# Layer-2 GAT phase: completion signal of the gathered-row normalisation split into source and destination halves, with its waits on Pool and PE rescaled

A Trainium2 kernel in raw Bass, reviewed for correctness before it was run.

## The reference

~~~python
import numpy as np
import jax
import jax.numpy as jnp
def _softmax(x, axis=-1):
    return jax.nn.softmax(x, axis=axis)
def _gelu(x):
    return jax.nn.gelu(x, approximate=True)
def _silu(x):
    return jax.nn.silu(x)
def _sigmoid(x):
    return jax.nn.sigmoid(x)
def _layernorm(x, axis=-1, eps=1e-05):
    m = jnp.mean(x, axis=axis, keepdims=True)
    v = jnp.var(x, axis=axis, keepdims=True)
    return (x - m) / jnp.sqrt(v + eps)
def _scatter_add(tgt, idx, src, axis=0):
    return tgt.at[idx].add(src)
def _segment_sum(src, seg, n):
    return jax.ops.segment_sum(src, seg, n)
kernel_name = 'mk_gnn_resnorm_d4_gnn_r64_b25edf'
def setup_inputs(seed: int=0):
    np.random.seed(seed)
    _w = jnp.asarray
    def _rec_inputs():
        import jax
        import jax.numpy as jnp
        _gk = jax.random.key(seed)
        x = -0.0002117 + 1 * jax.random.normal(jax.random.fold_in(_gk, 1), (100000, 256), jnp.float32)
        src = jax.random.randint(jax.random.fold_in(_gk, 2), (25000,), 0, 100000, jnp.int32)
        dst = jax.random.randint(jax.random.fold_in(_gk, 3), (25000,), 0, 100000, jnp.int32)
        _o = jnp.argsort(dst, stable=True)
        src = src[_o]
        dst = dst[_o]
        edge_weight = jax.random.uniform(jax.random.fold_in(_gk, 13), (25000,), jnp.float32, 0.0, 1)
        return (x, src, dst, edge_weight)
    x, src, dst, edge_weight = _rec_inputs()
    def _L0_gnn_setup():
        import jax, jax.numpy as jnp
        import numpy as np
        N = 100000
        E = 12500
        IN = 256
        H = 8
        D = 32
        HD = H * D
        HID = 128
        NEG_SLOPE = 0.2
        def _gat(h, W_fc, attn_l, attn_r, bias, src, dst):
            feat = (h @ W_fc).reshape(N, H, D)
            el = jnp.sum(feat * attn_l, axis=-1)
            er = jnp.sum(feat * attn_r, axis=-1)
            e = jax.nn.leaky_relu(el[src] + er[dst], NEG_SLOPE)
            mx = jax.ops.segment_max(e, dst, num_segments=N)
            mx = jnp.where(jnp.isfinite(mx), mx, 0.0)
            ee = jnp.exp(e - mx[dst])
            denom = jax.ops.segment_sum(ee, dst, num_segments=N)
            alpha = ee / denom[dst]
            msg = feat[src] * alpha[:, :, None]
            rst = jax.ops.segment_sum(msg, dst, num_segments=N)
            rst = rst + bias.reshape(H, D)
            return jax.nn.elu(rst).reshape(N, HD)
        key = jax.random.key(seed)
        ks = jax.random.split(key, 10)
        h = jax.random.normal(ks[0], (N, IN), dtype=jnp.float32)
        src = jax.random.randint(ks[1], (E,), 0, N)
        dst = jax.random.randint(ks[2], (E,), 0, N)
        s = 0.05
        W_fc = jax.random.normal(ks[3], (IN, HD), dtype=jnp.float32) * s
        attn_l = jax.random.normal(ks[4], (H, D), dtype=jnp.float32) * s
        attn_r = jax.random.normal(ks[5], (H, D), dtype=jnp.float32) * s
        bias = jnp.zeros((HD,), dtype=jnp.float32)
        sem_W1 = jax.random.normal(ks[6], (HD, HID), dtype=jnp.float32) * s
        sem_b1 = jnp.zeros((HID,), dtype=jnp.float32)
        sem_W2 = jax.random.normal(ks[7], (HID, 1), dtype=jnp.float32) * s
        return {'h': h, 'W_fc': W_fc, 'attn_l': attn_l, 'attn_r': attn_r, 'bias': bias, 'sem_W1': sem_W1, 'sem_b1': sem_b1, 'sem_W2': sem_W2, 'src': src, 'dst': dst}
    _L0_gnn_all = _L0_gnn_setup()
    _L0_gnn_in = {k: v for k, v in _L0_gnn_all.items() if k in ('W_fc', 'attn_l', 'attn_r', 'bias', 'sem_W1', 'sem_b1', 'sem_W2')}
    del _L0_gnn_all
    def _L1_gnn_setup():
        import jax, jax.numpy as jnp
        import numpy as np
        N = 100000
        E = 50000
        D_IN = 256
        D_OUT = 256
        key = jax.random.key(seed)
        k_x, k_w, k_r, k_c, k_v = jax.random.split(key, 5)
        x = jax.random.normal(k_x, (N, D_IN), dtype=jnp.float32)
        W = jax.random.normal(k_w, (D_OUT, D_IN), dtype=jnp.float32) / np.sqrt(D_IN)
        edge_row = jax.random.randint(k_r, (E,), 0, N, dtype=jnp.int32)
        edge_col = jax.random.randint(k_c, (E,), 0, N, dtype=jnp.int32)
        edge_val = jax.random.uniform(k_v, (E,), dtype=jnp.float32)
        return {'x': x, 'W': W, 'edge_row': edge_row, 'edge_col': edge_col, 'edge_val': edge_val}
    _L1_gnn_all = _L1_gnn_setup()
    _L1_gnn_in = {k: v for k, v in _L1_gnn_all.items() if k in ('W',)}
    del _L1_gnn_all
    def _L2_gnn_setup():
        import jax, jax.numpy as jnp
        import numpy as np
        N_NODES = 50000
        N_EDGES = 12500
        IN_CH = 256
        HEADS = 8
        HEAD_DIM = 32
        NEG_SLOPE = 0.2
        LN_EPS = 1e-05
        SOFTMAX_EPS = 1e-16
        key = jax.random.key(seed)
        k1, k2, k3, k4 = jax.random.split(key, 4)
        x = jax.random.normal(k1, (N_NODES, IN_CH), dtype=jnp.float32)
        edge_index = jax.random.randint(k2, (2, N_EDGES), 0, N_NODES, dtype=jnp.int64)
        lin_w = jax.random.normal(k3, (IN_CH, HEADS * HEAD_DIM), dtype=jnp.float32) * (1.0 / np.sqrt(IN_CH))
        att = jax.random.normal(k4, (HEADS, 2 * HEAD_DIM), dtype=jnp.float32) * 0.1
        ln_w = jnp.ones((HEADS * HEAD_DIM,), dtype=jnp.float32)
        ln_b = jnp.zeros((HEADS * HEAD_DIM,), dtype=jnp.float32)
        return {'x': x, 'edge_index': edge_index, 'lin_w': lin_w, 'att': att, 'ln_w': ln_w, 'ln_b': ln_b}
    _L2_gnn_all = _L2_gnn_setup()
    _L2_gnn_in = {k: v for k, v in _L2_gnn_all.items() if k in ('lin_w', 'att', 'ln_w', 'ln_b')}
    del _L2_gnn_all
    def _L3_gnn_setup():
        import jax, jax.numpy as jnp
        import numpy as np
        N_NODES = 100000
        N_EDGES = 50000
        IN_FEATS = 256
        OUT_FEATS = 256
        key = jax.random.key(seed)
        k1, k2, k3, k4, k5, k6 = jax.random.split(key, 6)
        features = jax.random.normal(k1, (N_NODES, IN_FEATS), dtype=jnp.float32)
        edge_src = jax.random.randint(k2, (N_EDGES,), 0, N_NODES, dtype=jnp.int64)
        edge_dst = jnp.sort(jax.random.randint(k3, (N_EDGES,), 0, N_NODES, dtype=jnp.int64))
        edge_weight = jax.random.uniform(k4, (N_EDGES,), dtype=jnp.float32)
        bound = 1.0 / np.sqrt(IN_FEATS)
        W = jax.random.uniform(k5, (OUT_FEATS, IN_FEATS), dtype=jnp.float32, minval=-bound, maxval=bound)
        b = jax.random.uniform(k6, (OUT_FEATS,), dtype=jnp.float32, minval=-bound, maxval=bound)
        return {'features': features, 'edge_src': edge_src, 'edge_dst': edge_dst, 'edge_weight': edge_weight, 'W': W, 'b': b}
    _L3_gnn_all = _L3_gnn_setup()
    _L3_gnn_in = {k: v for k, v in _L3_gnn_all.items() if k in ('W', 'b')}
    del _L3_gnn_all
    return {'x': x, 'src': src, 'dst': dst, 'edge_weight': edge_weight, 'L0_gnn_W_fc': _L0_gnn_in['W_fc'], 'L0_gnn_attn_l': _L0_gnn_in['attn_l'], 'L0_gnn_attn_r': _L0_gnn_in['attn_r'], 'L0_gnn_bias': _L0_gnn_in['bias'], 'L0_gnn_sem_W1': _L0_gnn_in['sem_W1'], 'L0_gnn_sem_b1': _L0_gnn_in['sem_b1'], 'L0_gnn_sem_W2': _L0_gnn_in['sem_W2'], 'L1_gnn_W': _L1_gnn_in['W'], 'L2_gnn_lin_w': _L2_gnn_in['lin_w'], 'L2_gnn_att': _L2_gnn_in['att'], 'L2_gnn_ln_w': _L2_gnn_in['ln_w'], 'L2_gnn_ln_b': _L2_gnn_in['ln_b'], 'L3_gnn_W': _L3_gnn_in['W'], 'L3_gnn_b': _L3_gnn_in['b']}
def reference(x, src, dst, edge_weight, L0_gnn_W_fc, L0_gnn_attn_l, L0_gnn_attn_r, L0_gnn_bias, L0_gnn_sem_W1, L0_gnn_sem_b1, L0_gnn_sem_W2, L1_gnn_W, L2_gnn_lin_w, L2_gnn_att, L2_gnn_ln_w, L2_gnn_ln_b, L3_gnn_W, L3_gnn_b):
    import jax
    import jax.numpy as jnp
    def _L0_gnn_ref(h, W_fc, attn_l, attn_r, bias, sem_W1, sem_b1, sem_W2, src, dst):
        import jax, jax.numpy as jnp
        import numpy as np
        N = 100000
        E = 12500
        IN = 256
        H = 8
        D = 32
        HD = H * D
        HID = 128
        NEG_SLOPE = 0.2
        def _gat(h, W_fc, attn_l, attn_r, bias, src, dst):
            feat = (h @ W_fc).reshape(N, H, D)
            el = jnp.sum(feat * attn_l, axis=-1)
            er = jnp.sum(feat * attn_r, axis=-1)
            e = jax.nn.leaky_relu(el[src] + er[dst], NEG_SLOPE)
            mx = jax.ops.segment_max(e, dst, num_segments=N)
            mx = jnp.where(jnp.isfinite(mx), mx, 0.0)
            ee = jnp.exp(e - mx[dst])
            denom = jax.ops.segment_sum(ee, dst, num_segments=N)
            alpha = ee / denom[dst]
            msg = feat[src] * alpha[:, :, None]
            rst = jax.ops.segment_sum(msg, dst, num_segments=N)
            rst = rst + bias.reshape(H, D)
            return jax.nn.elu(rst).reshape(N, HD)
        out = _gat(h, W_fc, attn_l, attn_r, bias, src, dst)
        z = out[:, None, :]
        w = (jnp.tanh(z @ sem_W1 + sem_b1) @ sem_W2).mean(0)
        beta = jax.nn.softmax(w, axis=0)
        return jnp.sum(beta * z, axis=1)
    def _L1_gnn_ref(x, W, edge_row, edge_col, edge_val):
        import jax, jax.numpy as jnp
        import numpy as np
        N = 100000
        E = 50000
        D_IN = 256
        D_OUT = 256
        support = jnp.einsum('nd,od->no', x.astype(jnp.float32), W.astype(jnp.float32))
        gathered = edge_val.astype(jnp.float32)[:, None] * support[edge_col]
        out = jax.ops.segment_sum(gathered, edge_row, num_segments=N)
        return out
    def _L2_gnn_ref(x, edge_index, lin_w, att, ln_w, ln_b):
        import jax, jax.numpy as jnp
        import numpy as np
        N_NODES = 50000
        N_EDGES = 12500
        IN_CH = 256
        HEADS = 8
        HEAD_DIM = 32
        NEG_SLOPE = 0.2
        LN_EPS = 1e-05
        SOFTMAX_EPS = 1e-16
        N = x.shape[0]
        src, dst = (edge_index[0], edge_index[1])
        xp = (x @ lin_w).reshape(N, HEADS, HEAD_DIM)
        att_i, att_j = (att[:, :HEAD_DIM], att[:, HEAD_DIM:])
        a_i = jnp.einsum('nhc,hc->nh', xp, att_i)
        a_j = jnp.einsum('nhc,hc->nh', xp, att_j)
        alpha = a_i[dst] + a_j[src]
        alpha = jnp.where(alpha >= 0, alpha, NEG_SLOPE * alpha)
        amax = jax.ops.segment_max(alpha, dst, num_segments=N)
        amax = jnp.where(jnp.isfinite(amax), amax, 0.0)
        ex = jnp.exp(alpha - amax[dst])
        denom = jax.ops.segment_sum(ex, dst, num_segments=N)
        alpha = ex / (denom[dst] + SOFTMAX_EPS)
        msg = xp[src] * alpha[:, :, None]
        out = jax.ops.segment_sum(msg, dst, num_segments=N)
        out = out.reshape(N, HEADS * HEAD_DIM)
        mu = out.mean(axis=-1, keepdims=True)
        var = ((out - mu) ** 2).mean(axis=-1, keepdims=True)
        out = (out - mu) * jax.lax.rsqrt(var + LN_EPS) * ln_w + ln_b
        out = jax.nn.elu(out)
        return out + x
    def _L3_gnn_ref(features, edge_src, edge_dst, edge_weight, W, b):
        import jax, jax.numpy as jnp
        import numpy as np
        N_NODES = 100000
        N_EDGES = 50000
        IN_FEATS = 256
        OUT_FEATS = 256
        msgs = features[edge_src] * edge_weight[:, None]
        agg = jax.ops.segment_sum(msgs, edge_dst, num_segments=N_NODES, indices_are_sorted=True)
        return jnp.einsum('ni,oi->no', agg, W) + b
    edge_index = jnp.stack([src, dst])
    x = _layernorm(x + _L0_gnn_ref(x, L0_gnn_W_fc, L0_gnn_attn_l, L0_gnn_attn_r, L0_gnn_bias, L0_gnn_sem_W1, L0_gnn_sem_b1, L0_gnn_sem_W2, src, dst), axis=-1)
    x = _layernorm(x + _L1_gnn_ref(x, L1_gnn_W, src, dst, edge_weight), axis=-1)
    x = _layernorm(x + _L2_gnn_ref(x, edge_index, L2_gnn_lin_w, L2_gnn_att, L2_gnn_ln_w, L2_gnn_ln_b), axis=-1)
    x = _layernorm(x + _L3_gnn_ref(x, src, dst, edge_weight, L3_gnn_W, L3_gnn_b), axis=-1)
    return x
_drawn_inputs = setup_inputs
def setup_inputs(seed=0):
    import zlib
    import numpy as np
    out = dict(_drawn_inputs(seed))
    spreads = {'L0_gnn_bias': (0.0, 0.1),
     'L0_gnn_sem_b1': (0.0, 0.1),
     'L2_gnn_ln_w': (1.0, 0.2),
     'L2_gnn_ln_b': (0.0, 0.1)}
    factors = {'L0_gnn_attn_l': 6.726, 'L0_gnn_attn_r': 8.0, 'L2_gnn_att': 5.087}
    for name, (base, spread) in spreads.items():
        noise = np.random.default_rng([zlib.crc32(name.encode()), seed]).standard_normal(out[name].shape)
        drawn = base * np.exp(spread * noise) if base else spread * noise
        out[name] = jnp.asarray(drawn.astype(out[name].dtype))
    for name, factor in factors.items():
        out[name] = (out[name] * factor).astype(out[name].dtype)
    return out
~~~

## The kernel before

This version passed the check below.

Parts that the change does not touch are left out, as marked.

~~~python
from contextlib import ExitStack
import numpy as np
import concourse.bass as bass
from concourse import mybir
F32 = mybir.dt.float32
I32 = mybir.dt.int32
ALU = mybir.AluOpType
ACT = mybir.ActivationFunctionType
AX = mybir.AxisListType
N, E, F = 100000, 25000, 256
H, D = 8, 32
P = 128
KC = F // P
U = 4
GE = U * P
G = -(-E // GE)
EP = G * GE
T = EP // P
R = 16
NB = P * R
NF = N // NB
W = F + 1
DUMP = N + 8
NT = DUMP + GE
FAR = float(1 << 20)
NONE = 65536.0
LOW = -1.0e30
LN_EPS = 1e-5
SOFTMAX_EPS = 1e-16
class Sems:
    def __init__(self, nc, ctx, tag):
        self.nc, self.ctx, self.tag, self.all = nc, ctx, tag, []
    def __call__(self, name):
        self.all.append(self.ctx.enter_context(self.nc.semaphore(f"{name}_{self.tag}")))
# ... lines 35 to 62 left out
HEAD = 3
TURNS = (G - 1 - HEAD - 2) // 2
# ... lines 65 to 85 left out
def build(nc, x, pair_idx, dst_lin, dst_prev, dst_cols, dst_next, w_cols, src_rev, src_rev_rows, dst_rev, dst_next_rev,
          w_rev, pos_rev, dump_col, ident_in, heads_in, later_in, w_fc, lin_w, w1t, w3t, attn_l, attn_r, att,
          bias_row, bias_cols, ln_w, ln_b, b3, out):
    node_table = nc.dram_tensor("node_table", [NT, W], F32, kind="Internal").ap()
    gat1_rows = nc.dram_tensor("gat1_rows", [EP, W], F32, kind="Internal").ap()
    gat2_rows = nc.dram_tensor("gat2_rows", [EP, W], F32, kind="Internal").ap()
    run_same = nc.dram_tensor("run_same", [1, EP], F32, kind="Internal").ap()
    run_pen = nc.dram_tensor("run_pen", [1, EP], F32, kind="Internal").ap()
    whole = ExitStack()
    with whole:
        def keep(name, shape, dt=F32):
            return whole.enter_context(nc.sbuf_tensor(name, shape, dt))
# ... lines 98 to 124 left out
def setup(nc, m):
    with ExitStack() as ctx:
        sb = lambda name, shape, dt=F32: ctx.enter_context(nc.sbuf_tensor(name, shape, dt))
# ... lines 128 to 146 left out
        ps_row = ctx.enter_context(nc.psum_tensor("ps_row", [1, P], F32))
        ps_col = ctx.enter_context(nc.psum_tensor("ps_col", [P, 1], F32))
# ... lines 149 to 237 left out
        sem.clear()
def norm_chain(nc, c, st, wk, half, n, rs, done):
    g = nc.gpsimd
    me, cve, mo, cvo = st[:, 0:n, 1], st[:, 0:n, 2], st[:, 0:n, 4], st[:, 0:n, 5]
    d, cv, s = wk[:, 0, 0:n], wk[:, 1, 0:n], wk[:, 2, 0:n]
    c.do(g.tensor_tensor(d, me, mo, ALU.subtract))
# ... lines 244 to 249 left out
    c.then(g.tensor_tensor(wk[:, 4, 0:n], wk[:, 4, 0:n], wk[:, 3, 0:n], ALU.add))
    c.then(g.tensor_tensor(rs[:, 0, 0:n], wk[:, 4, 0:n], half[:, 0:n], ALU.pow))
    g.tensor_tensor(rs[:, 1, 0:n], wk[:, 5, 0:n], rs[:, 0, 0:n], ALU.mult).then_inc(done, 1)
def gat_phase(nc, m, name, layer):
    two = layer == 2
    RW = W if two else F
    ends = m["node_table"][0:N, :] if two else m["x"]
    kept = m["gat2_rows"] if two else m["gat1_rows"]
    ident, heads, wgt = m["ident"], m["heads"], m["weights"][name]
    a_src, a_dst = m["att_src"][name], m["att_dst"][name]
    with ExitStack() as ctx:
        sb = lambda n, shape, dt=F32: ctx.enter_context(nc.sbuf_tensor(f"{n}_{layer}", shape, dt))
        pb = lambda n, shape: ctx.enter_context(nc.psum_tensor(f"{n}_{layer}", shape, F32))
        sem = Sems(nc, ctx, layer)
        two_of = lambda n, shape, dt=F32: [sb(f"{n}{i}", shape, dt) for i in range(2)]
        two_sems = lambda n: [sem(f"{n}{i}") for i in range(2)]
        idx = two_of("idx", [P, 2 * U], I32)
        pen = two_of("pen", [H, GE])
        raw = two_of("raw", [P, 2 * U, RW])
        rows = two_of("rows", [P, 2 * U, F]) if two else raw
        srcT = sb("srcT", [P, KC, GE])
        dstT = [sb("dstT", [P, KC, GE])] * 2 if two else two_of("dstT", [P, KC, GE])
        logit = sb("logit", [P, U * H])
        leaky = sb("leaky", [P, U * H])
        top = sb("top", [H, GE + 1])
        before_top = sb("before_top", [H, GE])
        diff = sb("diff", [H, 2, GE])
        probs = sb("probs", [H, 2, GE])
        den = sb("den", [H, GE + 1])
        rdenT = sb("rdenT", [P, U, H])
        wide = sb("wide", [P, U, F])
        pcopy = sb("pcopy", [P, KC, GE])
        msg = sb("msg", [P, KC, GE])
        agg = sb("agg", [P, KC, GE])
        carry = sb("carry", [P, KC])
        yT = sb("yT", [P, KC, GE])
        if two:
            yrow = sb("yrow", [P, U, F])
            y2row = sb("y2row", [P, U, F])
            erow = sb("erow", [P, U, F])
        else:
            yb = sb("yb", [P, KC, GE])
            eT = sb("eT", [P, KC, GE])
        kept_rows = two_of("kept_rows", [P, U, W])
        st_f, st_t, st_u = sb("st_f", [P, 2 * U, 6]), sb("st_t", [P, U, 6]), sb("st_u", [P, U, 6])
        rs_f, rs_t, rs_u = sb("rs_f", [P, 2, 2 * U]), sb("rs_t", [P, 2, U]), sb("rs_u", [P, 2, U])
        wk, half = sb("wk", [P, 6, R]), sb("half", [P, R])
        xb = two_of("xb", [P, R, RW])
        ob = two_of("ob", [P, R, W if not two else F])
        st_d = [sb(f"st_d{k}", [P, R, 6]) for k in range(3 if two else 1)]
        rs_d = [sb(f"rs_d{k}", [P, 2, R]) for k in range(3 if two else 1)]
        turn = pb("turn", [P, KC, GE])
        ps_heads = turn[0:H, 0, :]
        ps_logit = turn[:, 1, 0:U * H]
        ps_den = turn[:, 1, 2 * U * H:3 * U * H]
        feat = pb("feat", [P, KC, GE])
        bcast = [pb(f"bcast{c}", [P, GE]) for c in range(KC)]
        back = pb("back", [P, U, F])
        idx_in, pen_in, got, kept_out, x_in, o_out = (
            two_sems(n) for n in ("idx_in", "pen_in", "got", "kept_out", "x_in", "o_out"))
        marked, released = sem("marked"), sem("released")
        turned, copied, logits_done, logits_turned, leaky_ready, feats_done = (
            sem(n) for n in ("turned", "copied", "logits_done", "logits_turned", "leaky_ready", "feats_done"))
        wide_ready, pen_read, diffs_ready, exps_ready, dens_ready, dens_turned, rden_ready = (
            sem(n) for n in ("wide_ready", "pen_read", "diffs_ready", "exps_ready", "dens_ready", "dens_turned", "rden_ready"))
        spread, p_copied, msgs_done, scans_done, scaled, biased, negs, exps, y_ready, turned_back = (
            sem(n) for n in ("spread", "p_copied", "msgs_done", "scans_done", "scaled", "biased", "negs", "exps",
                             "y_ready", "turned_back"))
        t_stats, t_scalars, t_normed = sem("t_stats"), sem("t_scalars"), sem("t_normed")
        f_stats, f_scalars, rows_normed = sem("f_stats"), sem("f_scalars"), sem("rows_normed")
        affine, o_neg, o_exp, y2_done, u_stats, u_scalars, u_normed = (
            sem(n) for n in ("affine", "o_neg", "o_exp", "y2_done", "u_stats", "u_scalars", "u_normed"))
        x_lifted, x_added, v_added, x_scaled, d_normed = (
            sem(n) for n in ("x_lifted", "x_added", "v_added", "x_scaled", "d_normed"))
        d_stats = [sem(f"d_stats{k}") for k in range(3 if two else 1)]
        d_scalars = [sem(f"d_scalars{k}") for k in range(3 if two else 1)]
        vec_m, vec_t, vec_d, pool_n = sem("vec_m"), sem("vec_t"), sem("vec_d"), sem("pool_n")
        done = u_normed if two else t_normed
        row_of = lambda t, n: t[:, :].unsqueeze(1).to_broadcast([P, n, F])
        with nc.Block() as block:
            @block.gpsimd
            def _(pool):
                bound = pool.to_reg(N - 1)
                c = Steps(pool, pool_n)
                nc.gpsimd.memset(half[:, :], -0.5).then_inc(released, 1)
                pool.wait_ge(released, 1)
                def gathers(r, js):
                    if js[0] == 0:
                        pool.wait_ge(idx_in[r.b], (r.n + 1) * 16)
                        if r.past(2):
                            pool.wait_ge(rows_normed if two else turned, (r.g - 1) * (1 if two else 2))
                    pool.sem_inc(released, 1)
                    for j in js:
                        nc.gpsimd.indirect_dma_start(
                            raw[r.b][:, j, :], None, ends, bass.IndirectOffsetOnAxis(ap=idx[r.b][:, j:j + 1], axis=0),
                            bounds_check=bound, oob_is_err=False).then_inc(got[r.b], 16)
                def norm(r, st, n, rs, stats, used, scalars):
                    pool.wait_ge(stats, r.g + 1)
                    if r.past(1):
                        pool.wait_ge(used, r.g)
                    norm_chain(nc, c, st, wk, half, n, rs, scalars)
                    pool.wait_ge(scalars, r.g + 1)
                def add_row(r, plus, ready, value):
                    n = R if two else R // 2
                    pool.wait_ge(ready, value)
                    if r.past(2):
                        pool.wait_ge(o_out[r.b], r.n * 16)
                    nc.gpsimd.tensor_tensor(ob[r.b][:, 0:n, 0:F], xb[r.b][:, 0:n, 0:F], row_of(plus, n), ALU.add).then_inc(x_added, 1)
                def body(r):
                    c.start(r)
                    if two:
                        if r.has(2):
                            gathers(r.at(2), range(U, 2 * U))
                        if r.has(0):
                            norm(r, st_d[0], R, rs_d[0], d_stats[0], x_lifted, d_scalars[0])
                        if r.has(-2):
                            norm(r.at(-2), st_d[2], R, rs_d[2], d_stats[2], d_normed, d_scalars[2])
                        if r.has(-1):
                            norm(r.at(-1), st_u, U, rs_u, u_stats, u_normed, u_scalars)
                            add_row(r.at(-1), m["b3_b"], x_scaled, r.g)
                        if r.has(3):
                            gathers(r.at(3), range(U))
                        if r.has(0):
                            norm(r, st_d[1], R, rs_d[1], d_stats[1], x_scaled, d_scalars[1])
                            norm(r, st_t, U, rs_t, t_stats, t_normed, t_scalars)
                        if r.has(2):
                            norm(r.at(2), st_f, 2 * U, rs_f, f_stats, rows_normed, f_scalars)
                    else:
                        if r.has(2):
                            gathers(r.at(2), range(2 * U))
                        if r.has(-1):
                            norm(r.at(-1), st_d[0], R, rs_d[0], d_stats[0], d_normed, d_scalars[0])
                            norm(r.at(-1), st_t, U, rs_t, t_stats, t_normed, t_scalars)
                        if r.has(0):
                            add_row(r, m["elu_bias"], x_in[r.b], (r.n + 1) * 16)
                    c.end()
                first = Round(0, 0, 0)
                for r in (first, first.at(1)):
                    gathers(r, range(2 * U))
                if two:
                    for r in (first, first.at(1)):
                        c.start(Round(0, 0, 0))
                        norm(r, st_f, 2 * U, rs_f, f_stats, rows_normed, f_scalars)
                        c.end()
                    gathers(first.at(2), range(U))
                rounds(pool, body, 2 if two else 1)
            @block.sync
            def _(sp):
                def load_edges(r):
                    if r.past(2):
                        sp.wait_ge(got[r.b], r.n * 2 * U * 16)
                    sp.dma_start(idx[r.b][:, :], m["pair_idx"][bass.ds(r.g, 1), :, :].rearrange("a p n -> (a p) n")
                                 ).then_inc(idx_in[r.b], 16)
                def load_pen(r):
                    if r.past(2):
                        sp.wait_ge(pen_read, r.g - 1)
                    sp.dma_start(pen[r.b][:, :], m["run_pen"][0:1, bass.ds(r.g * GE, GE)].partition_broadcast(H)
                                 ).then_inc(pen_in[r.b], 16)
                def load_nodes(r):
                    if r.past(2):
                        sp.wait_ge(x_added, r.g - 1)
                        if not two:
                            sp.wait_ge(v_added, r.g - 1)
                    src = m["node_table"] if two else m["x"]
                    sp.dma_start(xb[r.b][:, :, :], src[bass.ds(block_rows(r), NB), :].rearrange("(p r) n -> p r n", p=P)
                                 ).then_inc(x_in[r.b], 16)
                def store(r):
                    dst = m["out"] if two else m["node_table"]
                    sp.wait_ge(d_normed, r.g + 1)
                    if r.static and r.g == G - 1:
                        sp.wait_ge(o_out[1 - r.b], (r.n + r.b) * 16)
                    sp.dma_start(dst[bass.ds(block_rows(r), NB), :].rearrange("(p r) n -> p r n", p=P), ob[r.b][:, :, :]
                                 ).then_inc(o_out[r.b], 16)
                def store_rows(r):
                    sp.wait_ge(done, r.g + 1)
                    sp.dma_start(kept[bass.ds(r.g * GE, GE), :].rearrange("(u p) n -> p u n", p=P), kept_rows[r.b][:, :, :]
                                 ).then_inc(kept_out[r.b], 16)
                def body(r):
                    if r.has(3):
                        load_edges(r.at(3))
                    if r.has(2):
                        load_pen(r.at(2))
                    if not two and r.has(1):
                        load_nodes(r.at(1))
                    if r.has(-1):
                        store_rows(r.at(-1))
                    if two and r.has(1):
                        load_nodes(r.at(1))
                    if r.has(-2 if two else -1):
                        store(r.at(-2 if two else -1))
                first = Round(0, 0, 0)
                load_edges(first)
                load_edges(first.at(1))
                load_pen(first)
                load_pen(first.at(1))
                load_nodes(first)
                load_edges(first.at(2))
                sp.wait_ge(marked, 1)
                rounds(sp, body, 2 if two else 1)
                for b in range(2):
                    sp.wait_ge(kept_out[b], (G + 1 - b) // 2 * 16)
                    sp.wait_ge(o_out[b], (G + 1 - b) // 2 * 16)
            @block.tensor
            def _(pe):
                def turn_side(r, side):
                    if side == 0:
                        if two:
                            pe.wait_ge(rows_normed, r.g + 1)
                        else:
                            pe.wait_ge(got[r.b], (r.n + 1) * 2 * U * 16)
                        if r.past(1):
                            pe.wait_ge(diffs_ready, r.g)
                            pe.wait_ge(rden_ready, r.g)
                    else:
                        pe.wait_ge(copied, r.g * 2 + 1)
                    for c in range(KC):
                        for u in range(U):
                            t = nc.tensor.transpose(turn[:, c, u * P:(u + 1) * P],
                                                    rows[r.b][:, side * U + u, c * P:(c + 1) * P], ident[:, :])
                    t.then_inc(turned, 1)
                def logits(r):
                    pe.wait_ge(copied, r.g * 2 + 2)
                    for u in range(U):
                        for k in range(2 * KC):
                            s = k < KC
                            t = nc.tensor.matmul(ps_logit[:, u * H:(u + 1) * H],
                                                 (srcT if s else dstT[r.b])[:, k % KC, u * P:(u + 1) * P],
                                                 (a_src if s else a_dst)[:, k % KC, :], start=(k == 0), stop=(k == 2 * KC - 1))
                    t.then_inc(logits_done, 1)
                def turn_logits(r):
                    pe.wait_ge(leaky_ready, r.g + 1)
                    for u in range(U):
                        t = nc.tensor.matmul(ps_heads[:, u * P:(u + 1) * P], leaky[:, u * H:(u + 1) * H], ident[:, :],
                                             start=True, stop=True)
                    t.then_inc(logits_turned, 1)
                def features(r):
                    if r.past(1):
                        pe.wait_ge(msgs_done, r.g * 2)
                    for c in range(KC):
                        for k in range(KC):
                            t = nc.tensor.matmul(feat[:, c, :], wgt[:, k, c * P:(c + 1) * P], srcT[:, k, :],
                                                 start=(k == 0), stop=(k == KC - 1))
                    t.then_inc(feats_done, 1)
                def spread_probs(r):
                    pe.wait_ge(exps_ready, r.g + 1)
                    for c in range(KC):
                        if r.past(1):
                            pe.wait_ge(scaled, r.g * 2 - 1 + c)
                        nc.tensor.matmul(bcast[c][:, :], heads[:, c, :], probs[:, 1, :], start=True, stop=True).then_inc(spread, 1)
                def spread_decays(r):
                    for c in range(KC):
                        pe.wait_ge(p_copied, r.g * 2 + c + 1)
                        nc.tensor.matmul(bcast[c][:, :], heads[:, c, :], probs[:, 0, :], start=True, stop=True).then_inc(spread, 1)
                def turn_sums(r):
                    pe.wait_ge(dens_ready, r.g + 1)
                    for u in range(U):
                        t = nc.tensor.matmul(ps_den[:, u * H:(u + 1) * H], den[:, 1 + u * P:1 + (u + 1) * P], ident[0:H, 0:H],
                                             start=True, stop=True)
                    t.then_inc(dens_turned, 1)
                def spread_rden(r):
                    pe.wait_ge(wide_ready, r.g + 1)
                    for c in range(KC):
                        pe.wait_ge(scans_done, r.g * 2 + c + 1)
                        for u in range(U):
                            t = nc.tensor.matmul(bcast[c][:, u * P:(u + 1) * P], wide[:, u, c * P:(c + 1) * P], ident[:, :],
                                                 start=True, stop=True)
                        t.then_inc(spread, 1)
                def turn_back(r):
                    if two:
                        pe.wait_ge(scaled, r.g * 2 + 2)
                    else:
                        pe.wait_ge(y_ready, r.g + 1)
                    if r.past(1):
                        pe.wait_ge(t_normed, r.g)
                    for u in range(U):
                        for c in range(KC):
                            t = nc.tensor.transpose(back[:, u, c * P:(c + 1) * P], yT[:, c, u * P:(u + 1) * P], ident[:, :])
                    t.then_inc(turned_back, 1)
                def body(r):
                    if r.has(0):
                        spread_probs(r)
                    if not two and r.has(-1):
                        turn_back(r.at(-1))
                    if two:
                        spread_decays(r)
                        spread_rden(r)
                        turn_back(r)
                        if r.has(1):
                            turn_side(r.at(1), 0)
                            turn_side(r.at(1), 1)
                            logits(r.at(1))
                            turn_logits(r.at(1))
                            features(r.at(1))
                            turn_sums(r.at(1))
                    else:
                        if r.has(1):
                            turn_side(r.at(1), 0)
                        if r.has(0):
                            spread_decays(r)
                        if r.has(1):
                            turn_side(r.at(1), 1)
                        if r.has(0):
                            spread_rden(r)
                        if r.has(1):
                            logits(r.at(1))
                            turn_logits(r.at(1))
                            features(r.at(1))
                            turn_sums(r.at(1))
                first = Round(0, 0, 0)
                turn_side(first, 0)
                turn_side(first, 1)
                logits(first)
                turn_logits(first)
                features(first)
                turn_sums(first)
                rounds(pe, body, 0 if two else 1)
            @block.scalar
            def _(act):
                nc.scalar.preload_act_table_set("natural_log_exp_and_others")
                def norm_rows(r):
                    act.wait_ge(f_scalars, r.g + 1)
                    if r.past(1):
                        act.wait_ge(turned, r.g * 2)
                    if r.past(2):
                        act.wait_ge(y2_done, r.g - 1)
                    for j in range(2 * U):
                        t = nc.scalar.activation(rows[r.b][:, j, :], raw[r.b][:, j, 0:F], ACT.Identity,
                                                 bias=rs_f[:, 1, j:j + 1], scale=rs_f[:, 0, j:j + 1])
                    t.then_inc(rows_normed, 1)
                def copy_side(r, side):
                    act.wait_ge(turned, r.g * 2 + 1 + side)
                    if side == 0 and r.past(1):
                        act.wait_ge(feats_done, r.g)
                    if side == 1 and r.past(2) and not two:
                        act.wait_ge(y_ready, r.g - 1)
                    nc.scalar.activation((dstT[r.b] if side else srcT)[:, :, :], turn[:, :, :], ACT.Copy).then_inc(copied, 1)
                def probabilities(r):
                    act.wait_ge(diffs_ready, r.g + 1)
                    if r.past(1):
                        act.wait_ge(spread, r.g * 6 - 2)
                        act.wait_ge(dens_ready, r.g)
                    nc.scalar.activation(probs[:, :, :], diff[:, :, :], ACT.Exp).then_inc(exps_ready, 1)
                def copy_probs(r):
                    for c in range(KC):
                        act.wait_ge(spread, r.g * 6 + c + 1)
                        if r.past(1):
                            act.wait_ge(msgs_done, r.g * 2)
                        nc.scalar.activation(pcopy[:, c, :], bcast[c][:, :], ACT.Copy).then_inc(p_copied, 1)
                def widen(r):
                    act.wait_ge(rden_ready, r.g + 1)
                    if r.past(1):
                        act.wait_ge(spread, r.g * 6)
                    nc.scalar.activation(wide[:, :, :].rearrange("p u (h c) -> p (u h) c", c=D),
                                         rdenT[:, :, :].rearrange("p u h -> p (u h)").unsqueeze(2).to_broadcast([P, U * H, D]),
                                         ACT.Copy).then_inc(wide_ready, 1)
                def elu_parts(r):
                    for c in range(KC):
                        act.wait_ge(scaled, r.g * 2 + c + 1)
                        if r.past(1):
                            act.wait_ge(y_ready, r.g)
                        nc.scalar.activation(yb[:, c, :], agg[:, c, :], ACT.Identity,
                                             bias=m["biasT"][:, c:c + 1]).then_inc(biased, 1)
                    act.wait_ge(biased, r.g * 2 + 2)
                    nc.scalar.activation(eT[:, :, :], yb[:, :, :], ACT.Relu, scale=-1.0).then_inc(negs, 1)
                    act.wait_ge(negs, r.g + 1)
                    nc.scalar.activation(eT[:, :, :], eT[:, :, :], ACT.Exp, scale=-1.0).then_inc(exps, 1)
                def norm_back(r):
                    act.wait_ge(t_scalars, r.g + 1)
                    if r.past(2) and not two:
                        act.wait_ge(kept_out[r.b], r.n * 16)
                    if two and r.past(1):
                        act.wait_ge(y2_done, r.g)
                    goal = yrow if two else kept_rows[r.b]
                    for u in range(U):
                        t = nc.scalar.activation(goal[:, u, 0:F], back[:, u, :], ACT.Identity,
                                                 bias=rs_t[:, 1, u:u + 1], scale=rs_t[:, 0, u:u + 1])
                    t.then_inc(t_normed, 1)
                def elu_rows(r):
                    act.wait_ge(affine, r.g + 1)
                    nc.scalar.activation(erow[:, :, :], yrow[:, :, :], ACT.Relu, scale=-1.0).then_inc(o_neg, 1)
                    act.wait_ge(o_neg, r.g + 1)
                    nc.scalar.activation(erow[:, :, :], erow[:, :, :], ACT.Exp, scale=-1.0).then_inc(o_exp, 1)
                def norm_kept(r):
                    act.wait_ge(u_scalars, r.g + 1)
                    if r.past(2):
                        act.wait_ge(kept_out[r.b], r.n * 16)
                    for u in range(U):
                        t = nc.scalar.activation(kept_rows[r.b][:, u, 0:F], y2row[:, u, :], ACT.Identity,
                                                 bias=rs_u[:, 1, u:u + 1], scale=rs_u[:, 0, u:u + 1])
                    t.then_inc(u_normed, 1)
                def scale_nodes(r, js):
                    act.wait_ge(d_scalars[1], r.g + 1)
                    for j in js:
                        t = nc.scalar.activation(xb[r.b][:, j, 0:F], xb[r.b][:, j, 0:F], ACT.Copy,
                                                 scale=rs_d[1][:, 0, j:j + 1])
                    if js[-1] == R - 1:
                        t.then_inc(x_scaled, 1)
                def norm_nodes(r, js):
                    act.wait_ge(d_scalars[2 if two else 0], r.g + 1)
                    rs = rs_d[2 if two else 0]
                    for j in js:
                        t = nc.scalar.activation(ob[r.b][:, j, 0:F], ob[r.b][:, j, 0:F], ACT.Identity,
                                                 bias=rs[:, 1, j:j + 1], scale=rs[:, 0, j:j + 1])
                    if js[-1] == R - 1:
                        t.then_inc(d_normed, 1)
                part = range(R // 2), range(R // 2, R)
                def body(r):
                    if two and r.has(-1):
                        norm_back(r.at(-1))
                    if r.has(0):
                        copy_probs(r)
                    if two:
                        if r.has(0):
                            widen(r)
                        if r.has(-1):
                            scale_nodes(r.at(-1), part[0])
                            elu_rows(r.at(-1))
                            scale_nodes(r.at(-1), part[1])
                        if r.has(1):
# ... lines 669 to 703 left out
            def _(v):
# ... lines 705 to 713 left out
                v.wait_ge(marked, 1)
                def stats(r, st, src, n, ready, read, first=0, last=True):
                    if r.past(1):
                        v.wait_ge(read, r.g)
                    for j in range(first, n):
                        t = nc.vector.bn_stats(st[:, j, :], src[:, j, 0:F])
                    if last:
                        t.then_inc(ready, 1)
# ... lines 722 to 789 left out
                def residual(r):
# ... lines 791 to 798 left out
                    v.wait_ge(y2_done, r.g + 1)
                    stats(r, st_u, y2row, U, u_stats, u_scalars)
                def lift_nodes(r):
                    v.wait_ge(d_scalars[0], r.g + 1)
# ... lines 803 to 808 left out
                    v.wait_ge(x_lifted, r.g + 1)
                    stats(r, st_d[1], xb[r.b], R, d_stats[1], d_scalars[1])
                def back_stats(r):
                    v.wait_ge(turned_back, r.g + 1)
                    stats(r, st_t, back, U, t_stats, t_scalars)
                def add_rows(r):
                    v.wait_ge(x_in[r.b], (r.n + 1) * 16)
# ... lines 816 to 819 left out
                def end_stats(r, last):
                    k = 2 if two else 0
                    v.wait_ge(x_added, r.g + 1)
                    if not two:
                        v.wait_ge(v_added, r.g + 1)
                    stats(r, st_d[k], ob[r.b], R if last else R // 2, d_stats[k], d_scalars[k], R // 2 if last else 0, last)
                def front_stats(r):
                    v.wait_ge(got[r.b], (r.n + 1) * 2 * U * 16)
                    stats(r, st_f, raw[r.b], 2 * U, f_stats, f_scalars)
                def body(r):
                    for c in (cm, ct, cd):
                        c.start(r)
                    if two:
                        if r.has(0):
                            v.wait_ge(x_in[r.b], (r.n + 1) * 16)
                            stats(r, st_d[0], xb[r.b], R // 2, d_stats[0], x_lifted, 0, False)
                            inverse(r)
                            stats(r, st_d[0], xb[r.b], R, d_stats[0], x_lifted, R // 2)
                            messages(r)
                            scans(r)
# ... lines 840 to 899 left out
def scatter_phase(nc, m, kept, table, tag):
    B = 4
# ... lines 902 to 909 left out
    with ExitStack() as ctx:
        sb = lambda n, shape, dt=F32: ctx.enter_context(nc.sbuf_tensor(f"{n}_{tag}", shape, dt))
# ... lines 912 to 949 left out
def add_phase(nc, m):
    ident, w1t = m["ident"], m["weights"]["w1t"]
    with ExitStack() as ctx:
        sb = lambda n, shape, dt=F32: ctx.enter_context(nc.sbuf_tensor(f"{n}_add", shape, dt))
        pb = lambda n, shape: ctx.enter_context(nc.psum_tensor(f"{n}_add", shape, F32))
# ... lines 955 to 1121 left out
def last_phase(nc, m):
    ident, w3t = m["ident"], m["weights"]["w3t"]
    with ExitStack() as ctx:
        sb = lambda n, shape, dt=F32: ctx.enter_context(nc.sbuf_tensor(f"{n}_last", shape, dt))
        pb = lambda n, shape: ctx.enter_context(nc.psum_tensor(f"{n}_last", shape, F32))
# ... lines 1127 to 1150 left out
        ends_stats, ends_scalars, y2_stats, y2_scalars = (
            sem(n) for n in ("ends_stats", "ends_scalars", "y2_stats", "y2_scalars"))
        lifted, co_ready, parts_ready, msgs_ready, turned, scans_done, prod_done, own_used, out_normed = (
            sem(n) for n in ("lifted", "co_ready", "parts_ready", "msgs_ready", "turned", "scans_done", "prod_done",
                             "own_used", "out_normed"))
        sidx_ready, marked, vec, pool_n, released = (sem(n) for n in ("sidx_ready", "marked", "vec", "pool_n", "released"))
        with nc.Block() as block:
# ... lines 1158 to 1275 left out
            def _(v):
# ... lines 1277 to 1311 left out
                def messages(r):
                    v.wait_ge(co_ready, r.g + 1)
                    v.wait_ge(parts_ready, r.g + 1)
                    if r.past(1):
                        v.wait_ge(turned, r.g)
                    for u in range(U):
                        t = nc.vector.scalar_tensor_tensor(out=mrow[:, u, :], in0=y2[:, u, :], scalar=co[:, 1, u:u + 1],
# ... lines 1319 to 1321 left out
                def sums(r):
                    v.wait_ge(same_in[r.b], (r.n + 1) * 16)
                    v.wait_ge(turned, r.g + 1)
                    if r.past(1):
                        v.wait_ge(prod_done, r.g)
# ... lines 1327 to 1372 left out
            def _(pe):
                def turn_rows(r):
# ... lines 1375 to 1377 left out
                    for k in range(KC):
                        for u in range(U):
                            t = nc.tensor.transpose(turn[:, k, u * P:(u + 1) * P], mrow[:, u, k * P:(k + 1) * P], ident[:, :])
                    t.then_inc(turned, 1)
                def products(r):
                    pe.wait_ge(scans_done, r.g + 1)
# ... lines 1384 to 1396 left out
def kernel(x, src, dst, edge_weight, L0_gnn_W_fc, L0_gnn_attn_l, L0_gnn_attn_r, L0_gnn_bias, L0_gnn_sem_W1,
# ... lines 1398 to 1426 left out
    aps = {k: nc.dram_tensor(k + "_dram", a.shape, mybir.dt.from_np(a.dtype), kind="ExternalInput").ap()
           for k, a in arrays.items()}
    out = nc.dram_tensor("out_dram", (N, F), F32, kind="ExternalOutput").ap()
# ... lines 1430 to 1433 left out
~~~

## The change

In the second GAT layer, ScalarE normalises eight gathered row blocks per round, four source and four destination, and used to signal `rows_normed` once after all eight. The change signals after each half, so TensorE can start turning the source rows while ScalarE still normalises the destination rows. Every wait that meant "the whole round is normalised" is rescaled to two counts per round. The second side's transposes get their own wait.

~~~diff
--- before.py
+++ after.py
@@ -336,18 +336,18 @@
                 def gathers(r, js):
                     if js[0] == 0:
                         pool.wait_ge(idx_in[r.b], (r.n + 1) * 16)
                         if r.past(2):
-                            pool.wait_ge(rows_normed if two else turned, (r.g - 1) * (1 if two else 2))
+                            pool.wait_ge(rows_normed if two else turned, (r.g - 1) * 2)
                     pool.sem_inc(released, 1)
                     for j in js:
                         nc.gpsimd.indirect_dma_start(
                             raw[r.b][:, j, :], None, ends, bass.IndirectOffsetOnAxis(ap=idx[r.b][:, j:j + 1], axis=0),
                             bounds_check=bound, oob_is_err=False).then_inc(got[r.b], 16)
-                def norm(r, st, n, rs, stats, used, scalars):
+                def norm(r, st, n, rs, stats, used, scalars, uses=1):
                     pool.wait_ge(stats, r.g + 1)
                     if r.past(1):
-                        pool.wait_ge(used, r.g)
+                        pool.wait_ge(used, r.g * uses)
                     norm_chain(nc, c, st, wk, half, n, rs, scalars)
                     pool.wait_ge(scalars, r.g + 1)
                 def add_row(r, plus, ready, value):
                     n = R if two else R // 2
@@ -372,9 +372,9 @@
                         if r.has(0):
                             norm(r, st_d[1], R, rs_d[1], d_stats[1], x_scaled, d_scalars[1])
                             norm(r, st_t, U, rs_t, t_stats, t_normed, t_scalars)
                         if r.has(2):
-                            norm(r.at(2), st_f, 2 * U, rs_f, f_stats, rows_normed, f_scalars)
+                            norm(r.at(2), st_f, 2 * U, rs_f, f_stats, rows_normed, f_scalars, 2)
                     else:
                         if r.has(2):
                             gathers(r.at(2), range(2 * U))
                         if r.has(-1):
@@ -388,9 +388,9 @@
                     gathers(r, range(2 * U))
                 if two:
                     for r in (first, first.at(1)):
                         c.start(Round(0, 0, 0))
-                        norm(r, st_f, 2 * U, rs_f, f_stats, rows_normed, f_scalars)
+                        norm(r, st_f, 2 * U, rs_f, f_stats, rows_normed, f_scalars, 2)
                         c.end()
                     gathers(first.at(2), range(U))
                 rounds(pool, body, 2 if two else 1)
             @block.sync
@@ -453,15 +453,17 @@
             def _(pe):
                 def turn_side(r, side):
                     if side == 0:
                         if two:
-                            pe.wait_ge(rows_normed, r.g + 1)
+                            pe.wait_ge(rows_normed, r.g * 2 + 1)
                         else:
                             pe.wait_ge(got[r.b], (r.n + 1) * 2 * U * 16)
                         if r.past(1):
                             pe.wait_ge(diffs_ready, r.g)
                             pe.wait_ge(rden_ready, r.g)
                     else:
+                        if two:
+                            pe.wait_ge(rows_normed, r.g * 2 + 2)
                         pe.wait_ge(copied, r.g * 2 + 1)
                     for c in range(KC):
                         for u in range(U):
                             t = nc.tensor.transpose(turn[:, c, u * P:(u + 1) * P],
@@ -574,9 +576,10 @@
                         act.wait_ge(y2_done, r.g - 1)
                     for j in range(2 * U):
                         t = nc.scalar.activation(rows[r.b][:, j, :], raw[r.b][:, j, 0:F], ACT.Identity,
                                                  bias=rs_f[:, 1, j:j + 1], scale=rs_f[:, 0, j:j + 1])
-                    t.then_inc(rows_normed, 1)
+                        if j % U == U - 1:
+                            t.then_inc(rows_normed, 1)
                 def copy_side(r, side):
                     act.wait_ge(turned, r.g * 2 + 1 + side)
                     if side == 0 and r.past(1):
                         act.wait_ge(feats_done, r.g)
~~~

## The check

The check is the build for the chip, then a run in the instruction-level simulator with its race detector on. The run must end, and the outputs must be finite and agree with the reference within bounds. The ways it can end:

A. it passes
B. a data race: two accesses to the same memory (SBUF, PSUM or DRAM) that nothing orders, a PSUM bank conflict among them
C. a semaphore race: a wait that different increments can meet, or an increment or clear that is not ordered with a wait and can change what the wait sees
D. deadlock or hang: instructions wait on each other for ever, whether the build finds the cycle, the simulator stops, or the run times out
E. NaN or inf turns up in an output or on the way
F. wrong values: finite, but they differ from the reference by more than the check allows
G. a read of memory that was never written or still holds another tile's data, or an access out of bounds
H. the build refuses the kernel: no space, an operand or instruction that the hardware rules do not allow, or a check of the builder such as low-precision accumulation
I. the chip stops the program with an error

## The review, before the run

The change alters one semaphore's unit, so the main risk is a wait left in the old unit. Next comes anything that relied on the stronger wait in front of `turn_side(r, 0)`.

**Increments.** `norm_rows` runs `for j in range(2 * U)` with U = 4. `if j % U == U - 1` is true at j = 3 and j = 7, so there are two increments per round, all from ScalarE in program order. After round g the count is 2g + 2. With G = 49 the total is 98. Layer 1 shows no use of `rows_normed`; its gathers wait on `turned`.

**Pool, reuse of `raw`.** `gathers(r)` overwrites the buffer of round g − 2, so rounds 0..g−2 must be normalised, which is 2(g − 1). The code waits `(r.g - 1) * 2`. For g = 2 that is 2, the j = 7 increment of round 0. Layer 1 keeps the same `turned` value. The second half of a split gather follows the first on Pool, so the one wait covers both.

**Pool, reuse of `rs_f`.** `norm` for round g overwrites scales that `norm_rows(g − 1)` reads through j = 7. It needs 2g and waits `r.g * uses` with uses = 2. Both layer-2 calls on `st_f`, prologue and body, pass 2. In the prologue, round 1 waits for 2, which round 0 supplies once `f_scalars` reaches 1. The other `norm` calls pass semaphores that still count once per round and keep uses = 1. A factor of 1 on a loop value was already built in the old `gathers` line, and a factor of 2 was built on Pool in layer 1.

**PE, reads of `rows`.** Side 0 reads blocks 0..3 and waits `r.g * 2 + 1`, the j = 3 increment of that round. Side 1 reads blocks 4..7 (`side * U + u`) and waits `r.g * 2 + 2`, the j = 7 increment. While PE reads blocks 0..3, ScalarE writes blocks 4..7 of the same tensor; these bytes are disjoint.

**Reuse of `rows`.** `norm_rows(g)` still waits `turned` ≥ 2g and `y2_done` ≥ g − 1. Both sides of every earlier round have then been read, and the residual has finished with the buffer from g − 2.

**PSUM `turn`.** Side 0 may start earlier, but it still waits on `diffs_ready` and `rden_ready` for the previous round. PE already waited for both copies of that round in `logits` and for `leaky_ready` in `turn_logits`. Side 1 still waits `copied` ≥ 2g + 1 before overwriting side 0's result. Normalisation goes from SBUF to SBUF and touches no bank.

**Consumers that depended on full normalisation indirectly.** Between side 0 and side 1 only `copy_side(r, 0)` runs on the result, and it needs source rows alone. The logits and everything after them follow side 1, which has the full wait. If the residual reads destination rows, it is ordered through that chain.

**Deadlock.** Each new PE wait is no stricter than the old single wait. `norm_rows` has no wait inside its j loop, so the second increment always follows the first. `copy_side(r, 0)` must already follow `norm_rows(r)` on ScalarE, since the old kernel could not have run otherwise. The Pool waits name the same events as before.

**Semaphore race.** One engine raises the count in order. Each threshold names one increment, and waits are "greater or equal". Two increments per round is already the pattern of `turned` and `copied`.

**Numerics, shapes, build.** Operands and arithmetic are unchanged. The cost is one more wait per round on PE and a doubled expression on Pool, both forms already used in the file.

**Least trust.** The omitted VectorE and ScalarE lines deserve it. A leftover `wait_ge(rows_normed, r.g + 1)` there would pass too early, and would be a race if nothing else supplied the order. The visible residual, front-statistics and lift code orders itself by other semaphores, and the old structure needs no such wait because the `turned` and logits chain supplies the order.

Chances: A 93%, B 3%, C 1%, D 1%, E 0.3%, F 0.7%, G 0.3%, H 0.5%, I 0.2%.

Forecast: A

## The result

The version passed the check.

## Which parts matter

Each of these was run through the same check:

- the change without its part at lines 340 to 340 (from `pool.wait_ge(rows_normed if two else turned, (r.g - 1) * (1 if two els`) of the kernel before: failed with a data race ("RaceCondition: Single-core race (core 0) / WRITE(raw1_2) without proper synchronization with prior op READ(raw1_2) which is Activation instruction #1782, but this WRITE is only synchronized with Activation instructions through #1778. The current op is SDMA packets on SWDGE queue 0 (qPoolDynamic) engines 0,1,2,3,4,5,6,7,8,9,10,11,12,13,14,15 (#1004 on engine 0). / Prior Instruction I-6538 : ACT Activation wait:S[turned_2]>=2 out=[dt.float32@rows1_2_set:[[2048, 128], [1, 256]]] in=[dt.float32@raw1_2_set:[[2056, 128], [1, 256]], dt.float32@rs_f_2_set+8:[[16")
- the change without its part at lines 464 to 578 (from `pe.wait_ge(copied, r.g * 2 + 1)`) of the kernel before: deadlocked ("DeadlockException: Deadlock detected! / simulate(): machine quiescent with 15 timeline(s) still parked — deadlock: /   core 0 I-4340: parked on SemWait { wait: SyncWait { sync_type: semaphore, id: 240, ant_name: Some("rows_normed_2"), wait_mode: sem_ge_imm, wait_value: Some(2), wait_reg: None }, receive_overhead_ns: 35 }")

## Why

**What changed in the count.** `rows_normed` now rises at j = 3 and j = 7 of each round, so it stands at 2g + 2 after round g. The check passed, and two runs with a part left out show what happens when producer and waits use different units.

**Refill of `raw`.** Round g gathers into the buffer that round g − 2 used, so rounds 0 to g − 2 must be normalised, which is a count of 2(g − 1). The new line waits `(r.g - 1) * 2`.

Leaving out this part (line 340) gave a data race on `raw1_2`. The reader it names is an Activation with `wait:S[turned_2]>=2`, reading `raw1_2` and `rs_f_2_set+8`.

- In `norm_rows` the wait is `act.wait_ge(turned, r.g * 2)`, so g = 1.
- `raw1` and `rows1` stand at offset 0, and 8 is the start of `rs_f[:, 1, :]`, so j = 0.

The writer is then the gather of round 3, the next round on that buffer. Its old threshold, 3 − 1 = 2, is already met by round 0 alone. On Pool the prologue norms ask for no more than 2. The norm of round 2, which asks for 4, comes after `gathers(r.at(3), range(U))` in the body, so no earlier wait on `rows_normed` covers the refill. A round 5 gather would wait for 4, which covers round 1.

**Producer against waits.** The part at lines 464 to 578 holds both the added side-1 wait on PE and the split increment. Without it `rows_normed` rises once per round while the other waits keep the new unit. The run deadlocked on `rows_normed_2` with wait value 2. The message does not name the engine; the code points to Pool.

- Pool, in its prologue: `norm` for round 1 waits `r.g * uses` = 2. Only after that does `norm_chain` raise `f_scalars` a second time.
- ScalarE: `norm_rows` of round 0 raises `rows_normed` to 1. Round 1 first waits `act.wait_ge(f_scalars, r.g + 1)` = 2.

Pool waits for ScalarE's second increment, and ScalarE waits for Pool's second set of scalars. The gather of round 2 also asks for 2, but it comes later on Pool. PE's round 1 asks for 3.

**Reuse of `rs_f`.** Both layer-2 calls on `st_f` pass 2, so round g waits for 2g. With a factor of 1, round 1 would wait for 1, the end of round 0's source half, while the activations for j = 4 to 7 may still read `rs_f`. A race is expected; not run.

**PE reads of `rows`.** Side 0 reads blocks 0 to 3 after 2g + 1, and ScalarE meanwhile writes blocks 4 to 7, which are other bytes. With the old `r.g + 1`, round 1 would start at 2, which round 0 alone supplies. A race is expected; not run.

**PSUM `turn`.** The waits on `diffs_ready` and `rden_ready` still guard side 0, and side 1 still waits for `copied` before it overwrites side 0's result.

**Not settled.** The side-1 wait was never left out alone. `copied` for side 0 comes from ScalarE. `copy_side(r, 0)` must follow `norm_rows(r)` there, since it waits for a turn that itself waits for the first half. Program order on ScalarE may therefore already give what the wait states. Whether PE gains any time was not measured.

## On a chip

No chip run is shown. The half-round signal treats the increment at j = 3 as meaning that j = 0 to 2 have finished too. The Trainium skill's PSUM page supports this, since it describes ScalarE's queue as strict FIFO and says that engine-attached increments fire on completion. An earlier start of PE may change real timing, which the simulator pass does not settle.

## The review in hindsight

The forecast of A was right. The deciding step was to rewrite each wait as a count of completed rounds and compare it with 2g + 2: 2(g − 1) for the refill of `raw`, 2g for `rs_f`, 2g + 1 and 2g + 2 for the two sides on PE.

The runs with a part left out agree with two of those counts. The refill wait, left in the old unit, became a race on `raw1_2`. With the producer left at one increment per round, the run stopped at `rows_normed_2` >= 2, which matches the review's prologue line "round 1 waits for 2, which round 0 supplies".

The review also derived from the code that `copy_side(r, 0)` follows `norm_rows(r)` on ScalarE. It used this only against a deadlock. The same fact suggests that the side-1 wait may repeat an order already given through `copied`. That does not affect the forecast.

Its least-trusted place, a leftover wait among the omitted lines, was a fair choice: the pass gives no sign of such a fault.

## What to carry to other kernels

When a semaphore changes from one increment per trip to several, list every wait on it, including waits passed in as arguments and waits that guard a refill, and work each one out for the first few trips. A threshold left in the old unit can pass too early, as the race on `raw1_2` shows. A threshold in the new unit against a producer in the old one can wait for an increment that does not come, as the deadlock shows. Include the prologue trips, where in this kernel the first threshold above the producer's count is reached.
